# A change to a kernel

A Trainium2 kernel in raw Bass. Each change is traced through the code before it is run; then its result is given, and at the end why.

## The inputs

From the reference program:

~~~python
kernel_name = 'mk_adaln_d1_jaxref_r2_3463e7'
_drawn_inputs = setup_inputs
def setup_inputs(seed: int=0):
    np.random.seed(seed)
    _w = jnp.asarray
    def _L0_attn_setup():
        import jax, jax.numpy as jnp
        import numpy as np
        D_MODEL = 512
        N_HEAD = 16
        SEG = 128
        HEAD_DIM = D_MODEL // N_HEAD
        SCALE = 1.0 / HEAD_DIM ** 0.5
        key = jax.random.key(seed)
        ks = jax.random.split(key, 9)
        B, L, D = (4, 2048, D_MODEL)
        s = 1.0 / np.sqrt(D)
        x = jax.random.normal(ks[0], (B, L, D), dtype=jnp.float32)
        Wq = jax.random.uniform(ks[1], (D, D), jnp.float32, -s, s)
        bq = jax.random.uniform(ks[2], (D,), jnp.float32, -s, s)
        Wk = jax.random.uniform(ks[3], (D, D), jnp.float32, -s, s)
        bk = jax.random.uniform(ks[4], (D,), jnp.float32, -s, s)
        Wv = jax.random.uniform(ks[5], (D, D), jnp.float32, -s, s)
        bv = jax.random.uniform(ks[6], (D,), jnp.float32, -s, s)
        Wo = jax.random.uniform(ks[7], (D, D), jnp.float32, -s, s)
        bo = jax.random.uniform(ks[8], (D,), jnp.float32, -s, s)
        return {'x': x, 'Wq': Wq, 'bq': bq, 'Wk': Wk, 'bk': bk, 'Wv': Wv, 'bv': bv, 'Wo': Wo, 'bo': bo}
    _L0_attn_in = _L0_attn_setup()
    def _L0_ffn_setup():
        import jax, jax.numpy as jnp
        import numpy as np
        B, S, D, H, E = (8, 1024, 512, 2048, 16)
        key = jax.random.key(seed)
        ks = jax.random.split(key, 4)
        sd = 1.0 / np.sqrt(D).astype(np.float32)
        sh = 1.0 / np.sqrt(H).astype(np.float32)
        return {'x': jax.random.normal(ks[0], (B, S, D), jnp.float32), 'Wg': jax.random.normal(ks[1], (D, E), jnp.float32) * sd, 'bg': jnp.zeros((E,), jnp.float32), 'W1': jax.random.normal(ks[2], (E, D, H), jnp.float32) * sd, 'b1': jnp.zeros((E, H), jnp.float32), 'W2': jax.random.normal(ks[3], (E, H, D), jnp.float32) * sh, 'b2': jnp.zeros((E, D), jnp.float32)}
    _L0_ffn_in = _L0_ffn_setup()
    _L0_c = _w((lambda *s: np.random.randn(*s).astype(np.float32) * 0.05)(4, 512))
    _L0_wmod = _w((lambda *s: np.random.randn(*s).astype(np.float32) * 0.05)(512, 6 * 512) * 512 ** (-0.5))
    _d = {'L0_attn_x': _L0_attn_in['x'], 'L0_attn_Wq': _L0_attn_in['Wq'], 'L0_attn_bq': _L0_attn_in['bq'], 'L0_attn_Wk': _L0_attn_in['Wk'], 'L0_attn_bk': _L0_attn_in['bk'], 'L0_attn_Wv': _L0_attn_in['Wv'], 'L0_attn_bv': _L0_attn_in['bv'], 'L0_attn_Wo': _L0_attn_in['Wo'], 'L0_attn_bo': _L0_attn_in['bo'], 'L0_ffn_Wg': _L0_ffn_in['Wg'], 'L0_ffn_bg': _L0_ffn_in['bg'], 'L0_ffn_W1': _L0_ffn_in['W1'], 'L0_ffn_b1': _L0_ffn_in['b1'], 'L0_ffn_W2': _L0_ffn_in['W2'], 'L0_ffn_b2': _L0_ffn_in['b2'], 'L0_c': _L0_c, 'L0_wmod': _L0_wmod}
    _x0 = _d['L0_attn_x']
    _d['L0_attn_x'] = jax.random.normal(jax.random.fold_in(jax.random.key(seed), 1), (4, 2048, 512), dtype=_x0.dtype)
    del _x0
    return _d
def setup_inputs(seed=0):
    import zlib
    import numpy as np
    out = dict(_drawn_inputs(seed))
    spreads = {'L0_ffn_bg': (0.0, 0.466), 'L0_ffn_b1': (0.0, 0.8), 'L0_ffn_b2': (0.0, 0.8)}
    factors = {'L0_attn_bq': 25.503, 'L0_attn_bk': 64.0, 'L0_attn_bv': 6.748, 'L0_attn_bo': 7.74}
    for name, (base, spread) in spreads.items():
        noise = np.random.default_rng([zlib.crc32(name.encode()), seed]).standard_normal(out[name].shape)
        drawn = base * np.exp(spread * noise) if base else spread * noise
        out[name] = jnp.asarray(drawn.astype(out[name].dtype))
    for name, factor in factors.items():
        out[name] = (out[name] * factor).astype(out[name].dtype)
    return out
~~~

## The kernel

This version passes the check below. Parts that the changes do not touch are left out, as marked.

~~~python
from contextlib import ExitStack
import concourse.bass as bass
from concourse import mybir
F32 = mybir.dt.float32
F32R = mybir.dt.float32r
BF16 = mybir.dt.bfloat16
I32 = mybir.dt.int32
ACT = mybir.ActivationFunctionType
ALU = mybir.AluOpType
AX_X = mybir.AxisListType.X
P = 128
GS = 4
ROWS = GS * P
# ... lines 14 to 21 left out
class Group:
    def __init__(self, half, par):
        self.half, self.par, self.n = half, par, half * 2 + par
    def plus(self, k):
        q = self.par + k
        return Group(self.half + q // 2, q % 2)
def build_block(nc, x, wq, bq, wk, bk, wv, bv, wo, bo, wg, bg, w1, b1, w2, b2, cond, wmod, out):
    NBATCH, L, D = x.shape
    T = NBATCH * L
    KC = D // P
    NG = T // ROWS
    GPB = L // ROWS
    NSEG = T // P
    E = wg.shape[1]
    H = w1.shape[2]
    CAP = -(-T // E)
    HB = 512
    NB = H // HB
    HC = HB // P
    assert D == 512 and ROWS == 512 and CAP == ROWS and KC == 4 and HC == 4 and NSEG == 64 and NB % 2 == 0
    x_rows = x.rearrange("b l d -> (b l) d")
    out_rows = out.rearrange("b l d -> (b l) d")
# ... lines 44 to 50 stand in the diff
    limit = nc.sbuf_usable_end
    sizes = {F32: 4, F32R: 4, BF16: 2, I32: 4}
    cursor = [base]
    def at(name, shape, dt, offset):
# ... lines 55 to 59 left out
    def keep(name, shape, dt):
        t, end = at(name, shape, dt, cursor[0])
        cursor[0] = end + (-end) % 32
        return t
# ... lines 64 to 68 left out
    def over(start, *tensors):
        made = []
        for name, shape, dt in tensors:
            t, start = at(name, shape, dt, start)
            made.append(t)
        return made
    ident = keep("ident", [P, P], F32)
    tri = keep("tri", [P, P], BF16)
    ones = keep("ones", [P, P], BF16)
    seg_sel = keep("seg_sel", [P, GS, P], BF16)
    grows = [keep(f"grows{i}", [P, D], BF16) for i in range(2)]
    QUAD = P // KC
    wg_s = keep("wg_s", [P, KC, QUAD], F32)
    b1_col = keep("b1_col", [P, E * H // P], F32)
    tokids = keep("tokids", [P, NSEG], I32)
    eidx = keep("eidx", [P, GS, E], F32)
    bg_bc = keep("bg_bc", [P, E], F32)
    mod_col = keep("mod_col", [P, 2, KC, NBATCH], F32)
    u_col = keep("u_col", [P, KC], F32)
    bias_col = keep("bias_col", [P, 3 * KC], F32)
    qc_bc = keep("qc_bc", [P, NBATCH], F32)
    half_neg = keep("half_neg", [P, GS], F32)
    count = keep("count", [P, E], BF16)
    over_tile = keep("over_tile", [P, GS, GS - 1], F32)
    tile_ends = keep("tile_ends", [P, GS, GS - 1], F32)
    expert_rows = keep("expert_rows", [1, E + 1], I32)
    onehot = keep("onehot", [P, GS, E], BF16)
    lg, lg_d, lg_v, lg_e, lg_r = (keep(f"lg{i}", [P, GS, E], F32) for i in range(5))
    osum = keep("osum", [P, E], F32)
    per_tok = keep("per_tok", [P, 24, GS], F32)
    (LG_MX, V_MIN, RANK, OVER, SLOT_A, SLOT_B, TILE, LG_SUM, MX, MXC, NEGB, PSUMS, PREC, VE1, MN1, RS1, NR1,
     VE2, MN2, RS2, NR2, QC, QCS, QRAW) = (per_tok[:, i, :] for i in range(24))
    stats = [keep(f"stats{i}", [P, GS, 6], F32) for i in range(2)]
    mv = [keep(f"mv{i}", [P, GS, 2], F32) for i in range(2)]
    slot_i = [keep(f"slot_i{i}", [P, GS], I32) for i in range(2)]
    pay = [keep(f"pay{i}", [P, GS, 2], I32) for i in range(2)]
    sc_t = keep("sc_t", [P, KC, NBATCH], F32)
    bk_cols = keep("bk_cols", [P, KC, NBATCH], F32)
    q_const = keep("q_const", [P, 4], F32)
# ... lines 108 to 114 stand in the diff
    r_m, r_v, r_xa, r_ht, r_split, r_xr = (region(16) for _ in range(6))
    r_gt, r_u, r_h2, r_h2t, r_p = region(8), region(16), region(16), region(8), region(6)
    r_tab, r_raw0 = region(32), region(8)
    full = [P, KC, D]
    m_hi, m_lo = over(r_m, ("m_hi", full, F32R), ("m_lo", full, F32R))
    v_hi, v_lo = over(r_v, ("v_hi", full, F32R), ("v_lo", full, F32R))
    xa = over(r_xa, ("xa0", full, F32), ("xa1", full, F32))
    ht = over(r_ht, ("ht0", full, F32), ("ht1", full, F32))
    ht_hi, ht_lo = over(r_split, ("ht_hi", full, F32R), ("ht_lo", full, F32R))
    xr = over(r_xr, ("xr0", full, F32), ("xr1", full, F32))
    gt, = over(r_gt, ("gt", full, F32))
# ... lines 126 to 134 stand in the diff
    wv_s, wo_s = over(r_u, ("wv_s", full, F32), ("wo_s", full, F32))
    *m_f, g_u = over(cursor[0], *((f"m_f{c}", [P, D], F32) for c in range(KC - 1)), ("g_u", [NSEG, D], F32))
    wo_t, = over(r_h2t, ("wo_t", full, F32))
    vo_f, = over(r_raw0, ("vo_f", full, F32))
    wm_a, = over(r_xa + 8 * KB, ("wm_a", full, F32))
    wm_b, = over(r_ht + 8 * KB, ("wm_b", full, F32))
    wm_c, wm_d = over(r_xr, ("wm_c", full, F32), ("wm_d", full, F32))
    wm_s = [wm_a, wm_b, wm_d, wm_c, wm_b, wm_a]
    modr, sc_rows = over(r_h2, ("modr", [NBATCH, 7, D], F32), ("sc_rows", [NBATCH, D], F32))
    g_x, g_a, g_b = over(r_p, ("g_x", [NSEG, D], F32), ("g_a", [NSEG, D], F32), ("g_b", [NSEG, D], F32))
    b1_rows, bo_row, bqk, hg_t = over(r_tab, ("b1_rows", [P, 2, P], F32), ("bo_row", [1, D], F32),
                                      ("bqk", [NBATCH, 2, D], F32), ("hg_t", [P, KC, NSEG], F32))
    g_split, brow, u_row, gg_t = over(r_tab + 8 * KB, ("g_split", [NSEG, 3, D], BF16), ("brow", [P, D], F32),
                                      ("u_row", [1, D], F32), ("gg_t", [P, KC, NSEG], F32))
    sg, pg, pg_t, table_init, sc_tmp, bias_rows, g_c, m_f3 = over(
        r_tab + 16 * KB, ("sg", [NSEG, NSEG], F32), ("pg", [NSEG, P], F32),
        ("pg_t", [NSEG, NSEG], F32), ("table_init", [P, E * CAP // P, 2], I32),
        ("sc_tmp", [NBATCH, D], F32), ("bias_rows", [3 * KC, P], F32),
        ("g_c", [NSEG, D], F32), ("m_f3", [P, D], F32))
# ... lines 154 to 161 stand in the diff
    w2_hi[0], w2_lo[0] = over(r_split, ("w2_hi0", full, F32R), ("w2_lo0", full, F32R))
    w2_hi[1], w2_lo[1] = over(r_xr, ("w2_hi1", full, F32R), ("w2_lo1", full, F32R))
    h1_f, = over(r_ht + 8 * KB, ("h1_f", full, F32))
    xh, = over(r_gt, ("xh", full, F32))
    bt_hi, bt_lo = over(r_u, ("bt_hi", full, F32R), ("bt_lo", full, F32R))
    h1_hi, h1_lo = [None] * 2, [None] * 2
    h1_hi[0], h1_lo[0] = over(r_h2, ("h1_hi0", full, F32R), ("h1_lo0", full, F32R))
    xo, = over(r_h2t, ("xo", full, F32))
    b2_bc, table, tok_f, batch_f, gb_index = over(
        r_p, ("b2_bc", [P, D], F32), ("table", [P, E, GS, 2], I32), ("tok_f", [P, E * GS], F32),
        ("batch_f", [P, 4, E * GS], F32), ("gb_index", [P, E * GS], I32))
    h1_hi[1], h1_lo[1], gb_rows, yo = over(
        r_tab, ("h1_hi1", full, F32R), ("h1_lo1", full, F32R), ("gb_rows", full, F32),
        ("yo", full, F32))
# ... lines 176 to 179 left out
    y_bank, h_bank = banks[:4], banks[4:]
    def sem(name):
        return stack.enter_context(nc.semaphore(name))
# ... lines 183 to 188 stand in the diff
    wm_in = [sem(f"wm_in{i}") for i in range(6)]
    wg_in, bg_in, bo_in, bqk_in, b1_in = (sem(f"{k}_in") for k in ("wg", "bg", "bo", "bqk", "b1"))
    pro_full, pro_evac = sem("pro_full"), sem("pro_evac")
    sc_step, sc_exp, sc_ready = sem("sc_step"), sem("sc_exp"), sem("sc_ready")
    m_step, v_step, m_split, v_split = sem("m_step"), sem("v_step"), sem("m_split"), sem("v_split")
# ... lines 194 to 211 left out
    pt_full, pt_hi_done, pt_split, av_full, av_taken = (sem(k) for k in (
        "pt_full", "pt_hi_done", "pt_split", "av_full", "av_taken"))
    x2_ready, ln2_step, ln2_ready, ln2_rstd, xn2_done, h2_scaled, h2_ready = (sem(k) for k in (
# ... lines 215 to 229 stand in the diff
        "w1_hi_done", "w1_split", "w2_hi_done", "w2_split"))
    rows_cleared, xo_in, b2_in = sem("rows_cleared"), sem("xo_in"), sem("b2_in")
    xh_in = [sem(f"xh_in{j}") for j in range(GS)]
    bt_full, bt_hi_done, bt_split = sem("bt_full"), sem("bt_hi_done"), sem("bt_split")
# ... lines 234 to 236 left out
    sp_passed, pe_passed, act_passed, dve_passed, pool_passed = (sem(f"{k}_passed") for k in (
        "sp", "pe", "act", "dve", "pool"))
    def wait_past(eng, s, n):
        if not isinstance(n, int) or n > 0:
            eng.wait_ge(s, n)
    def stand_alone(eng, passed):
        eng.sem_inc(passed, 1)
# ... lines 244 to 247 left out
    def t1_bank(g, k):
        return t1_last if k == KC - 1 and not (isinstance(g.n, int) and g.n == 0) else big[k]
# ... lines 250 to 253 left out
    (MCH, SCT, BCOL, FIRST4, WOT, UCOL, MCOL, VCH, HGT, LATE4, GROWS, GGT, SG, BROW, PGT, TG, B1T,
# ... lines 255 to 257 left out
    def quadrant(q, j, rows):
        return pro_bank(q)[j * QUAD:j * QUAD + rows, :]
# ... lines 260 to 271 left out
    def _(sp):
        def w_rows(w):
            return w.rearrange("(c p) n -> p c n", p=P)
        def group_rows(rows, g):
            return rows[bass.ds(g.n * ROWS, ROWS), :].rearrange("(s p) d -> p s d", p=P)
        def load_x(g):
            sp.dma_start(xa[g.par][:], group_rows(x_rows, g)).then_inc(x_in[g.par], 16)
# ... lines 279 to 285 left out
        def load_wmod(m):
            sp.dma_start(wm_s[m][:], wmod[:, m * D:(m + 1) * D].rearrange("(c p) n -> p c n", p=P)) \
# ... lines 288 to 290 left out
        for i, b in enumerate((bq, bk)):
            sp.dma_start(bqk[:, i, :], b.rearrange("(a d) -> a d", a=1).to_broadcast([NBATCH, D])).then_inc(bqk_in, 16)
# ... lines 293 to 296 left out
        sp.dma_start(bg_bc[:], bg.rearrange("(a d) -> a d", a=1).to_broadcast([P, E])).then_inc(bg_in, 16)
# ... lines 298 to 310 left out
        def spread(row, n):
            return mod_dram[:, row, :].unsqueeze(0).to_broadcast([n, NBATCH, D])
        for b in range(NBATCH):
            seg = slice(b * (NSEG // NBATCH), (b + 1) * (NSEG // NBATCH))
            sp.dma_start(g_b[seg, :], mod_dram[b:b + 1, VC, :].to_broadcast([NSEG // NBATCH, D])).then_inc(vcg_in, 16)
            sp.dma_start(q_const_g[seg, :], qc_dram[b:b + 1, :].to_broadcast([NSEG // NBATCH, 1])).then_inc(qcg_in, 16)
        sp.dma_start(vc_tab[:], spread(VC, P)).then_inc(tab_in, 16)
        sp.dma_start(qc_bc[:], qc_dram.rearrange("b a -> a b").to_broadcast([P, NBATCH])).then_inc(qc_in, 16)
# ... lines 319 to 325 left out
        sp.wait_ge(pro_evac, PRO_END)
        sp.dma_start(ga_tab[:], spread(GA, P)).then_inc(late_tab_in, 16)
        sp.wait_ge(g_stored, 16)
# ... lines 329 to 335 stand in the diff
                load_x(i.plus(2))
            if cur:
                wait_past(sp, av_full, 4 * i.n - 4)
                sp.dma_start(grows[i.par][0:3 * GS, :], global_dram[bass.ds(i.n * 3 * GS, 3 * GS), :]) \
                    .then_inc(grows_in[i.par], 16)
                if not isinstance(i.n, int) or i.n >= 2:
                    sp.wait_ge(xn2_done, 4 * i.n - 4)
                    stand_alone(sp, sp_passed)
                    sp.wait_ge(x2_stored[i.par], 16 * i.half)
                sp.dma_start(xr[i.par][:], group_rows(x_rows, i)).then_inc(xr_in[i.par], 16)
            if prev:
# ... lines 347 to 361 stand in the diff
            sp.dma_start(raw[2 * par + 1][:], w2_block(n)).then_inc(w2_in[par], 16)
        w1_flat = w1.rearrange("e d h -> (e d) h")
        w2_flat = w2.rearrange("e h d -> (e h) d")
        def w1_block(n):
            e, b = n
            return w1_flat[bass.ds(e * D, D), b * HB:(b + 1) * HB].rearrange("(c p) h -> p c h", p=P)
        def w2_block(n):
            e, b = n
            return w2_flat[bass.ds(e * H + b * HB, HB), :].rearrange("(c p) d -> p c d", p=P)
        sp.wait_ge(s_full, NG)
        sp.wait_ge(qc_raw, 4 * NG)
# ... lines 373 to 381 stand in the diff
        sp.dma_start(b2_bc[:], b2[0:1, :].to_broadcast([P, D])).then_inc(b2_in, 16)
        def expert(e, first, last):
            for b in range(NB):
                n = e * NB + b
                ahead = (e, b + 2) if b + 2 < NB else (e + 1, b + 2 - NB)
                if not (last and b + 2 >= NB):
                    sp.wait_ge(w1_split, n + 1)
# ... lines 389 to 394 stand in the diff
                    sp.dma_start(b2_bc[:], b2[bass.ds(e, 1), :].to_broadcast([P, D])).then_inc(b2_in, 16)
        expert(0, True, False)
        with sp.Fori(1, E - 1) as e:
            expert(e, False, False)
        expert(E - 1, False, True)
        for par in range(2):
            sp.wait_ge(x2_stored[par], 16 * (NG // 2))
# ... lines 402 to 404 left out
    def _(pe):
        def product(q, last):
            last.then_inc(pro_full, 1)
        def bank_free(q):
            wait_past(pe, pro_evac, q - 7 if q < HGT else q - 3)
# ... lines 410 to 424 left out
        pe.wait_ge(pro_evac, BCOL + 1)
# ... lines 426 to 440 left out
        pe.wait_ge(pro_evac, FIRST4 + 1)
# ... lines 442 to 454 left out
        pe.wait_ge(pro_evac, WOT + KC)
# ... lines 456 to 481 left out
        pe.wait_ge(pro_evac, VCH + KC)
# ... lines 483 to 491 left out
        pe.wait_ge(pro_evac, HGT + 1)
        bank_free(GROWS)
        for k in range(KC):
            pe.matmul(pro_bank(GROWS)[0:NSEG, :], hg_t[:, k, :], m_f[k][:], start=(k == 0), stop=(k == KC - 1))
            last = pe.matmul(pro_bank(GROWS)[NSEG:2 * NSEG, :], hg_t[:, k, :], vo_f[:, k, :],
                             start=(k == 0), stop=(k == KC - 1))
        product(GROWS, last)
        pe.wait_ge(m_split, KC)
        g_tile(Group(0, 0), 0)
        pe.wait_ge(pro_evac, GROWS + 1)
# ... lines 502 to 506 left out
        pe.wait_ge(pro_evac, GGT + 1)
# ... lines 508 to 522 left out
        pe.wait_ge(pro_evac, PGT + 1)
# ... lines 524 to 531 left out
        pe.wait_ge(v_split, KC)
        pe.wait_ge(wg_in, 16)
        pe.wait_ge(made, POOL_MADE)
        def ranks(g):
# ... lines 536 to 538 left out
            pe.matmul(pos_bank[:, 0:GS * E].rearrange("p (s e) -> p s e", e=E), ones[:],
                      count[:].unsqueeze(1).to_broadcast([P, GS, E]), start=False, stop=False)
            for s in range(GS - 1):
                last = pe.matmul(pos_bank[:, (s + 1) * E:GS * E].rearrange("p (s e) -> p s e", e=E), ones[:],
                                 onehot[:, s:s + 1, :].to_broadcast([P, GS - 1 - s, E]),
                                 start=False, stop=(s == GS - 2))
            last.then_inc(pos_full, 1)
        def iteration(i, cur, prev, prev2, nxt, prev3):
            n = i.n
            p1, p2 = i.plus(-1), i.plus(-2)
            g_tiles = cur and not (isinstance(n, int) and n == 0)
            if g_tiles:
                g_tile(i, 0)
            if prev3:
                pe.wait_ge(parts_out, i.plus(-3).n + 1)
                if prev2:
                    pe.wait_ge(pt_split, p2.n + 1)
                stand_alone(pe, pe_passed)
                wait_past(pe, lg_step, i.plus(-3).n)
# ... lines 558 to 562 left out
            if prev2:
                pe.wait_ge(h2_ready, 4 * p2.n + 4)
                if not cur:
                    pe.wait_ge(u_split, 4 * NG)
                for k in range(KC):
                    if cur and k >= 2:
                        pe.wait_ge(gt_done, 4 * n + k - 1)
                    if prev and big[(k + 2) % 4] is s_bank:
                        pe.wait_ge(exp_done, 4 * p1.n + 4)
                    for s in range(GS):
                        last = pe.transpose(big[(k + 2) % 4][:, chunk(s)], h2[p2.par][:, s, chunk(k)], ident[:])
                    last.then_inc(h2t_full, 1)
            if prev3:
                ranks(i.plus(-3))
            if g_tiles:
                if prev2:
                    pe.wait_ge(h2t_done, 4 * p2.n + 1)
                g_tile(i, 2)
            if prev:
# ... lines 582 to 585 left out
            if g_tiles:
                if prev2:
                    pe.wait_ge(h2t_done, 4 * p2.n + 2)
                elif prev:
                    pe.wait_ge(exp_done, 4 * p1.n + 4)
                g_tile(i, 3)
            if prev:
                pe.wait_ge(u_split, 4 * p1.n + 4)
                pe.wait_ge(pt_split, p1.n + 1)
                pe.wait_ge(grows_in[p1.par], 16 * (p1.half + 1))
                if prev2:
                    pe.wait_ge(h2t_done, 4 * p2.n + 4)
                for s in range(GS):
                    if cur:
# ... lines 600 to 603 left out
            if cur:
                for s in range(GS):
                    if prev:
# ... lines 607 to 613 left out
            if prev2:
# ... lines 615 to 619 left out
            if cur and not g_tiles:
                pe.wait_ge(pro_evac, PRO_END)
# ... lines 622 to 645 left out
        def filled_tiles(rows, tile, passed_over=lambda: None, between=lambda: None):
# ... lines 647 to 656 left out
        def gathered_transpose(e, rows):
            wait_past(pe, relu_done, 4 * NB * e)
            def tile(j):
                pe.wait_ge(xh_in[j], 16 * (e + 1))
                for k in range(KC):
                    last = pe.transpose(h_bank[k][:, chunk(j)], xh[:, j, chunk(k)], ident[:])
                    if j == 0:
                        last.then_inc(bt_full, 1)
# ... lines 665 to 689 left out
        def results(e, b, rows, between=lambda: None):
# ... lines 691 to 708 left out
        def first_expert():
            rows = rows_of(0)
# ... lines 711 to 716 left out
        def expert(e):
            rows = rows_of(e)
# ... lines 719 to 734 left out
        pe.wait_ge(pos_full, NG)
        pe.wait_ge(route, RT * NG)
# ... lines 737 to 744 left out
    def _(act):
        def copy_out(q, dst, src, scale=1.0):
            act.wait_ge(pro_full, q + 1)
            act.activation(dst, src, ACT.Copy, scale=scale).then_inc(pro_evac, 1)
# ... lines 749 to 757 left out
        act.activation(bk_cols[:], pro_bank(BCOL)[:, KC:2 * KC].unsqueeze(2).to_broadcast([P, KC, NBATCH]),
                       ACT.Copy).then_inc(pro_evac, 1)
# ... lines 760 to 772 left out
        def modulate(g):
            for k in range(KC):
                act.wait_ge(t1_full, 4 * g.n + k + 1)
                act.wait_ge(pro_evac, MCOL + 1)
# ... lines 777 to 790 left out
        ins.then_inc(pro_evac, 1)
# ... lines 792 to 797 left out
        act.wait_ge(pro_full, GROWS + 1)
# ... lines 799 to 805 left out
        ins.then_inc(pro_evac, 1)
# ... lines 807 to 876 left out
        with act.Fori(2, NG // 2 - 1) as half:
            for par in range(2):
                iteration(Group(half, par), True, True, True, True, True)
        iteration(Group(NG // 2 - 1, 0), True, True, True, True, True)
        iteration(Group(NG // 2 - 1, 1), True, True, True, False, True)
        iteration(Group(NG // 2, 0), False, True, True, False, True)
        iteration(Group(NG // 2, 1), False, False, True, False, True)
        iteration(Group(NG // 2 + 1, 0), False, False, False, False, True)
        def w2_high(n, e, b):
            act.wait_ge(w2_in[b % 2], 16 * (NB // 2 * e + b // 2 + 1))
            results_done(act, e, b)
            act.activation(w2_hi[b % 2][:], raw[2 * (b % 2) + 1][:], ACT.Copy).then_inc(w2_hi_done, 1)
        def relu(e, b, j):
# ... lines 890 to 894 left out
            stand_alone(act, act_passed)
            bias = b1_col[:, bass.ds(e * (H // P) + b * HC + j, 1)]
            act.activation(h1_hi[b % 2][:, j, :], h_bank[j][:, :], ACT.Relu, bias=bias)
            act.activation(h1_f[:, j, :], h_bank[j][:, :], ACT.Relu, bias=bias).then_inc(relu_done, 1)
        def gate_rows(e):
            act.wait_ge(gate_ready, e + 1)
            act.wait_ge(gb_in, 16 * GS * (e + 1))
            for j in range(GS):
                act.activation(gb_rows[:, j, :], gb_rows[:, j, :], ACT.Copy, scale=gate_x[:, j:j + 1]) \
                    .then_inc(gb_gated, 1)
        def rows_high(e):
            for k in range(KC):
                act.wait_ge(bt_full, 4 * e + k + 1)
# ... lines 908 to 922 left out
        with act.Fori(1, E - 1) as e:
# ... lines 924 to 927 left out
    def _(dve):
# ... lines 929 to 947 left out
        def layer_stats(g, rows, step, ready, per_step, st, mvt, ve, mn, used, parts=P, segs=GS):
            used()
            for s in range(segs):
                dve.bn_stats(st[0:parts, s, :], rows[:, s, :]).then_inc(step, 1)
            dve.wait_ge(step, per_step * g + segs)
            stand_alone(dve, dve_passed)
# ... lines 954 to 958 left out
        def stats1(g):
            dve.wait_ge(x_in[g.par], 16 * (g.half + 1))
            layer_stats(g.n, xa[g.par], ln1_step, ln1_ready, 8, stats[0], mv[0], VE1, MN1,
                        lambda: wait_past(dve, xn_done, 4 * g.n))
        def split_weights(q, src, hi, lo, done, step):
            for c in range(KC):
                dve.wait_ge(pro_evac, q + c + 1)
# ... lines 966 to 971 left out
        layer_stats(0, g_x[:].unsqueeze(1), gsum_step, gsum_stats, 0, stats[1], mv[1], VE2, MN2, lambda: None, NSEG, 1)
# ... lines 973 to 977 left out
        dve.wait_ge(pro_evac, FIRST4 + 1)
# ... lines 979 to 992 left out
        split_weights(VCH, [vo_f[:, c, :] for c in range(KC)], v_hi, v_lo, v_split, v_step)
# ... lines 994 to 1007 left out
        dve.wait_ge(pro_evac, LATE4 + 1)
# ... lines 1009 to 1023 left out
        dve.wait_ge(pro_evac, BROW + 1)
        dve.wait_ge(bo_in, 16)
        dve.tensor_tensor(brow[0:1, :], brow[0:1, :], bo_row[:], ALU.add).then_inc(brow_ready, 1)
        dve.wait_ge(pro_evac, TG + 1)
# ... lines 1028 to 1034 left out
        dve.wait_ge(pro_evac, PRO_END)
# ... lines 1036 to 1039 left out
        def query_const(g):
            b = batch_of(g)
            for s in range(GS):
                if s > 0:
                    dve.wait_ge(qc_raw, 4 * g.n + s)
                dve.scalar_tensor_tensor(out=qc_junk, in0=xa[g.par][:, s, :], scalar=1.0,
                                         in1=vc_tab[:, bass.ds(b, 1), :].rearrange("p b d -> p (b d)"), op0=ALU.mult,
                                         op1=ALU.mult, accum_out=QRAW[:, s:s + 1]).then_inc(qc_raw, 1)
            dve.wait_ge(qc_raw, 4 * g.n + 4)
            dve.tensor_scalar(QCS2[g.par], QRAW, qc_bc[:, bass.ds(b, 1)], SCALE, ALU.add, ALU.mult) \
# ... lines 1050 to 1052 left out
        def route_logits(g):
# ... lines 1054 to 1058 left out
            dve.tensor_tensor(lg[:], lg[:], bg_bc[:].unsqueeze(1).to_broadcast(tok4), ALU.add).then_inc(route, 1)
# ... lines 1060 to 1062 left out
            dve.tensor_tensor(lg_d[:], lg[:], LG_MX.unsqueeze(2).to_broadcast(tok4), ALU.subtract).then_inc(route, 1)
# ... lines 1064 to 1069 left out
            dve.tensor_tensor(onehot[:], lg_v[:], V_MIN.unsqueeze(2).to_broadcast(tok4), ALU.is_equal) \
                .then_inc(route, 1)
        def route_slots(g):
# ... lines 1073 to 1080 left out
            dve.tensor_scalar(OVER, RANK, float(CAP), float(NO_TOKEN), ALU.is_ge, ALU.mult).then_inc(route, 1)
            dve.tensor_tensor(over_tile[:], RANK.unsqueeze(2).to_broadcast([P, GS, GS - 1]), tile_ends[:], ALU.is_ge) \
# ... lines 1083 to 1089 left out
            dve.scalar_tensor_tensor(out=SLOT_B, in0=V_MIN, scalar=float(CAP), in1=SLOT_A, op0=ALU.mult, op1=ALU.add) \
                .then_inc(route, 1)
            dve.wait_ge(route, r + 13)
            dve.scalar_tensor_tensor(out=SLOT_A, in0=TILE, scalar=1.0 - GS * P, in1=SLOT_B, op0=ALU.mult, op1=ALU.add) \
# ... lines 1094 to 1099 stand in the diff
            dve.tensor_tensor(count[:], count[:], osum[:], ALU.add).then_inc(route, 1)
            dve.wait_ge(route_exp, g.n + 1)
            dve.reduce_sum(LG_SUM, lg_e[:], AX_X).then_inc(route, 1)
            dve.wait_ge(route, r + 18)
            dve.reciprocal(pay[g.par][:, :, 1].bitcast(F32), LG_SUM).then_inc(route, 1)
            dve.tensor_copy(pay[g.par][:, :, 0], tokids[:, bass.ds(g.n * GS, GS)]).then_inc(route, 1)
        def iteration(i, cur, prev, prev2, nxt, prev3):
            n = i.n
            p1, p2, p3 = i.plus(-1), i.plus(-2), i.plus(-3)
            if prev:
# ... lines 1110 to 1117 left out
            if prev3:
                route_logits(p3)
            if prev:
# ... lines 1121 to 1123 left out
                dve.tensor_tensor(prob[:], prob[:], PREC.unsqueeze(2).to_broadcast([P, GS, P]), ALU.mult) \
                    .then_inc(prob_ready, 1)
            if nxt:
                stats1(i.plus(1))
            if prev:
# ... lines 1129 to 1131 left out
            if prev3:
                route_slots(p3)
            if prev:
# ... lines 1135 to 1141 stand in the diff
                    dve.tensor_tensor(h2[p1.par][:, s, :], big[s][:, :],
                                      ga_tab[:, bass.ds(batch_of(p1), 1), :].rearrange("p b d -> p (b d)"), ALU.mult) \
                        .then_inc(av_taken, 1)
                    dve.wait_ge(av_taken, 4 * p1.n + s + 1)
                    dve.tensor_tensor(xr[p1.par][:, s, :], xr[p1.par][:, s, :], h2[p1.par][:, s, :], ALU.add) \
# ... lines 1147 to 1150 left out
            if prev and not cur:
                for s in range(LAST_POOL_SEG):
                    rows = h2[p1.par][:, s, :]
                    dve.wait_ge(xn2_done, 4 * p1.n + s + 1)
                    dve.tensor_tensor(rows, rows, cb_tab[:, batch_of(p1), :], ALU.mult).then_inc(last_scaled, 1)
                    dve.wait_ge(last_scaled, s + 1)
                    dve.tensor_tensor(rows, rows, sb_tab[:, batch_of(p1), :], ALU.add).then_inc(h2_ready, 1)
            if cur:
# ... lines 1159 to 1164 left out
            if nxt:
                split_rows(i.plus(1))
        def split_w1(n, e, b):
            dve.wait_ge(w1_in[b % 2], 16 * (NB // 2 * e + b // 2 + 1))
            wait_past(dve, h1_full, 4 * n - 4)
            dve.tensor_copy(w1_hi[b % 2][:], raw[2 * (b % 2)][:]).then_inc(w1_hi_done, 1)
            dve.wait_ge(w1_hi_done, n + 1)
            dve.tensor_tensor(w1_lo[b % 2][:], raw[2 * (b % 2)][:], w1_hi[b % 2][:].bitcast(F32), ALU.subtract) \
# ... lines 1173 to 1179 left out
        with dve.Fori(3, NG // 2 - 1) as half:
            for par in range(2):
                iteration(Group(half, par), True, True, True, True, True)
        iteration(Group(NG // 2 - 1, 0), True, True, True, True, True)
        iteration(Group(NG // 2 - 1, 1), True, True, True, False, True)
        iteration(Group(NG // 2, 0), False, True, True, False, True)
        iteration(Group(NG // 2, 1), False, False, True, False, True)
        iteration(Group(NG // 2 + 1, 0), False, False, False, False, True)
        def w2_low(n, b):
            dve.wait_ge(w2_hi_done, n + 1)
            dve.tensor_tensor(w2_lo[b % 2][:], raw[2 * (b % 2) + 1][:], w2_hi[b % 2][:].bitcast(F32), ALU.subtract) \
# ... lines 1191 to 1198 left out
        def rows_low(e):
            for k in range(KC):
                dve.wait_ge(bt_hi_done, 4 * e + k + 1)
                dve.tensor_tensor(bt_lo[:, k, :], h_bank[k][:, :], bt_hi[:, k, :].bitcast(F32), ALU.subtract) \
                    .then_inc(bt_split, 1)
        def result_rows(e, finish=False):
            if finish:
                dve.wait_ge(gb_gated, 4 * e + GS)
                dve.wait_ge(xo_in, 16 * GS * (e + 1))
            for i in range(GS):
# ... lines 1209 to 1214 left out
                if finish:
                    dve.wait_ge(y_taken, q + 1)
                    dve.tensor_tensor(yo[:, j, :], yo[:, j, :], gb_rows[:, j, :], ALU.mult).then_inc(y_scaled, 1)
                    dve.wait_ge(y_scaled, q + 1)
# ... lines 1219 to 1229 stand in the diff
        for b in range(2, NBATCH + 1):
            dve.wait_ge(index_step, b)
            dve.scalar_tensor_tensor(out=batch_f[:, b - 1, :], in0=tok_f[:], scalar=float(L * b),
                                     in1=batch_f[:, b - 2, :], op0=ALU.is_ge, op1=ALU.add).then_inc(index_step, 1)
        dve.wait_ge(index_step, NBATCH + 1)
# ... lines 1235 to 1251 stand in the diff
                elif not last:
                    split_w1(n + 1, e + 1, 0)
                for j in range(1, HC):
# ... lines 1255 to 1258 left out
                if b == 2:
                    if not first:
                        for j in range(GS):
                            dve.wait_ge(y_sent[j], 16 * e)
                        dve.wait_ge(gb_gated, 4 * e)
                        stand_alone(dve, dve_passed)
                    dve.tensor_copy(tok_x[:], tok[:, bass.ds(GS * e, GS), 0]).then_inc(tok_x_ready, 1)
                    dve.tensor_copy(tok_g[:], gb_index[:, bass.ds(GS * e, GS)]).then_inc(tok_x_ready, 1)
                    dve.tensor_copy(gate_x[:], tok[:, bass.ds(GS * e, GS), 1].bitcast(F32)).then_inc(gate_ready, 1)
            if not last:
                rows_low(e + 1)
        expert(0, True, False)
        expert(1, False, False)
        with dve.Fori(2, E - 1) as e:
# ... lines 1273 to 1276 left out
    def _(pool):
# ... lines 1278 to 1305 left out
        def normalise1(g):
            inverse_root(g.n, ln1_ready, ln1_rstd, VE1, MN1, RS1, NR1)
            pool.wait_ge(ln1_rstd, 2 * g.n + 2)
            stand_alone(pool, pool_passed)
            for s in range(GS):
                pool.tensor_scalar(xa[g.par][:, s, :], xa[g.par][:, s, :], RS1[:, s:s + 1], NR1[:, s:s + 1], ALU.mult,
                                   ALU.add).then_inc(xn_done, 1)
# ... lines 1313 to 1318 stand in the diff
                           pattern=[[-(NSEG // NBATCH), NBATCH], [0, NSEG // NBATCH]], channel_multiplier=1) \
            .then_inc(gsum_masked, 1)
        pool.wait_ge(gsum_masked, 1)
# ... lines 1322 to 1341 stand in the diff
                    pool.wait_ge(late_tab_in, 48)
                last_group = isinstance(p1.n, int) and p1.n == NG - 1
                first_seg = LAST_POOL_SEG if last_group else 0
                for s in range(first_seg, GS):
                    rows = h2[p1.par][:, s, :]
                    pool.wait_ge(xn2_done, 4 * p1.n + s + 1)
                    stand_alone(pool, pool_passed)
                    pool.tensor_tensor(rows, rows, cb_tab[:, bass.ds(b, 1), :].rearrange("p b d -> p (b d)"), ALU.mult) \
                        .then_inc(h2_scaled, 1)
                    pool.wait_ge(h2_scaled, 4 * p1.n + s + 1 - first_seg)
# ... lines 1352 to 1357 stand in the diff
        iteration(Group(1, 1), True, True, True)
        with pool.Fori(2, NG // 2 - 1) as half:
            for par in range(2):
# ... lines 1361 to 1379 stand in the diff
            stand_alone(pool, pool_passed)
            gather(gb_rows, mod_dram.rearrange("b r d -> (b r) d"), tok_g, gb_in, NBATCH * 7)
            gather(xo, out_rows, tok_x, xo_in)
        def finish_rows(e):
            pool.wait_ge(xo_in, 16 * GS * (e + 1))
            for i in range(GS):
                q, j = 4 * e + i, GS - 1 - i
                if not (isinstance(e, int) and e == E - 1):
                    pool.wait_ge(gb_gated, 4 * e + j + 1)
# ... lines 1389 to 1392 left out
                pool.wait_ge(y_ready, q + 1)
                stand_alone(pool, pool_passed)
                pool.indirect_dma_start(out=out_rows, out_offset=bass.IndirectOffsetOnAxis(tok_x[:, j:j + 1], 0),
# ... lines 1396 to 1410 stand in the diff
        gather_x(E - 1)
        finish_rows(E - 1)
    stack.close()
# ... lines 1414 to 1416 left out
def kernel(**inputs):
# ... lines 1418 to 1423 left out
    for name in _INS:
        a = _np.ascontiguousarray(inputs[name])
        arrays[f"in_{name}_dram"] = a
        args.append(nc.dram_tensor(f"in_{name}_dram", a.shape, _mybir.dt.from_np(a.dtype), kind="ExternalInput").ap())
    shape = inputs["L0_attn_x"].shape
    out = nc.dram_tensor("out_0_dram", shape, _mybir.dt.float32, kind="ExternalOutput").ap()
# ... lines 1430 to 1432 left out
~~~

## The check

Each version is built for the chip and then run in the instruction-level simulator with its race detector on. The run must end, and the outputs must be finite and agree with the reference within bounds. A version can fail by a data race, a semaphore race, a deadlock, NaN or inf, wrong values, a read of memory that it has not written, or a refusal by the build. The simulator fills memory that was never written with NaN and refuses most reads of bytes that still belong to an earlier tile.

## Change 1, to the kernel above

~~~diff
--- before.py
+++ after.py
@@ -44,7 +44,7 @@
     mod_dram = nc.dram_tensor("mod_rows", (NBATCH, 7, D), F32, kind="Internal").ap()
     qc_dram = nc.dram_tensor("query_consts", (NBATCH, 1), F32, kind="Internal").ap()
     global_dram = nc.dram_tensor("global_rows", (NSEG * 3, D), BF16, kind="Internal").ap()
-    h2_dram = nc.dram_tensor("h2_rows", (T, D), F32, kind="Internal").ap()
+    slot_dram = nc.dram_tensor("slot_rows", (E * CAP, D), F32, kind="Internal").ap()
     table_dram = nc.dram_tensor("slot_table", (E * CAP, 2), I32, kind="Internal").ap()
     KB = 1024
     base = nc.sbuf_base + (-nc.sbuf_base) % 64
@@ -108,7 +108,6 @@
     q_const_g = keep("q_const_g", [NSEG, 1], F32)
     bv_pad = keep("bv_pad", [P, KC, QUAD], F32)
     quad_sum = keep("quad_sum", [P, NSEG], F32)
-    tok_h = keep("tok_h", [P, GS], I32)
     tok_x = keep("tok_x", [P, GS], I32)
     tok_g = keep("tok_g", [P, GS], I32)
     gate_x = keep("gate_x", [P, GS], F32)
@@ -126,9 +125,11 @@
     u_hi, u_lo = over(r_u, ("u_hi", full, F32R), ("u_lo", full, F32R))
     h2 = over(r_h2, ("h2_0", full, F32), ("h2_1", full, F32))
     h2t, = over(r_h2t, ("h2t", full, F32))
+    stage, = over(r_raw0, ("stage", full, F32))
     seg_sq = [P, GS, P]
     prob, pt_hi, pt_lo = over(r_p, ("prob", seg_sq, F32), ("pt_hi", seg_sq, F32R), ("pt_lo", seg_sq, F32R))
     logit_parts, = over(cursor[0], ("logit_parts", [P, ROWS], F32))
+    no_rows, = over(r_raw0, ("no_rows", [P, D], F32))
     batch_rows = [P, NBATCH, D]
     ga_tab, cb_tab, sb_tab, vc_tab = over(r_tab, *((f"{k}_tab", batch_rows, F32) for k in ("ga", "cb", "sb", "vc")))
     wq_s, wk_s = over(r_xr, ("wq_s", full, F32), ("wk_s", full, F32))
@@ -154,8 +155,8 @@
     m_f.append(m_f3)
     qc_junk = prob[:].rearrange("p s t -> p (s t)")
     QCS2 = [QC, QCS]
-    raw = over(r_raw0, ("raw0", full, F32)) + over(r_xa, ("raw1", full, F32), ("raw2", full, F32)) \
-        + over(r_ht, ("raw3", full, F32))
+    raw = over(r_xa, ("raw0", full, F32), ("raw1", full, F32)) + over(r_ht, ("raw2", full, F32)) \
+        + over(r_raw0, ("raw3", full, F32))
     w1_hi, w1_lo, w2_hi, w2_lo = [None] * 2, [None] * 2, [None] * 2, [None] * 2
     w1_hi[0], w1_lo[0] = over(r_m, ("w1_hi0", full, F32R), ("w1_lo0", full, F32R))
     w1_hi[1], w1_lo[1] = over(r_v, ("w1_hi1", full, F32R), ("w1_lo1", full, F32R))
@@ -183,6 +184,7 @@
     made = sem("made")
     ident_made = sem("ident_made")
     init_made = sem("init_made")
+    no_rows_made, slots_cleared = sem("no_rows_made"), sem("slots_cleared")
     wg_cleared = sem("wg_cleared")
     cond_in, bias_in, wv_in, wo_in, summ_in = (sem(f"{k}_in") for k in ("cond", "bias", "wv", "wo", "summ"))
     wqk_in = [sem(f"wqk_in{k}") for k in range(KC)]
@@ -215,15 +217,16 @@
         "x2_ready", "ln2_step", "ln2_ready", "ln2_rstd", "xn2_done", "h2_scaled", "h2_ready"))
     last_scaled = sem("last_scaled")
     x2_stored = [sem(f"x2_stored{i}") for i in range(2)]
-    h2_stored = [sem(f"h2_stored{i}") for i in range(2)]
+    h2_staged = [sem(f"h2_staged{i}") for i in range(2)]
     h2t_full, h2t_done, parts_full, parts_out, lg_full = (sem(k) for k in (
         "h2t_full", "h2t_done", "parts_full", "parts_out", "lg_full"))
     lg_step = sem("lg_step")
     route, route_exp, pos_full = (sem(k) for k in ("route", "route_exp", "pos_full"))
     scattered = [sem(f"scattered{i}") for i in range(2)]
+    rows_sent = [sem(f"rows_sent{i}") for i in range(2)]
     count_full, rows_counted = sem("count_full"), sem("rows_counted")
-    table_in, index_step, tok_h_ready, tok_x_ready, gate_ready, gb_in, gb_gated = (sem(k) for k in (
-        "table_in", "index_step", "tok_h_ready", "tok_x_ready", "gate_ready", "gb_in", "gb_gated"))
+    table_in, index_step, tok_x_ready, gate_ready, gb_in, gb_gated = (sem(k) for k in (
+        "table_in", "index_step", "tok_x_ready", "gate_ready", "gb_in", "gb_gated"))
     w1_in = [sem(f"w1_in{i}") for i in range(2)]
     w2_in = [sem(f"w2_in{i}") for i in range(2)]
     w1_hi_done, w1_split, w2_hi_done, w2_split = (sem(k) for k in (
@@ -329,7 +332,12 @@
         sp.dma_start(cb_tab[:], spread(CB, P)).then_inc(late_tab_in, 16)
         sp.wait_ge(table_cleared, 16)
         sp.dma_start(sb_tab[:], spread(SB, P)).then_inc(late_tab_in, 16)
-        def iteration(i, cur, prev, load2):
+        def clear_slots(quarter):
+            rows = slot_dram.rearrange("(q p a) d -> q p a d", q=4, p=P)[quarter]
+            sp.dma_start(rows, no_rows[:].unsqueeze(1).to_broadcast([P, E * CAP // P // 4, D])) \
+                .then_inc(slots_cleared, 16)
+        sp.wait_ge(no_rows_made, 1)
+        def iteration(i, cur, prev, prev2, load2):
             if load2:
                 sp.wait_ge(t1_full, 4 * i.n + 4)
                 sp.wait_ge(qc_raw, 4 * i.n + 4)
@@ -347,15 +355,28 @@
                 g = i.plus(-1)
                 sp.wait_ge(x2_ready, 4 * g.n + 4)
                 sp.dma_start(group_rows(out_rows, g), xr[g.par][:]).then_inc(x2_stored[g.par], 16)
+            if prev2:
+                if isinstance(i.n, int) and i.n == 2:
+                    sp.wait_ge(slots_cleared, 16 * 4)
+                g, before = i.plus(-2), i.plus(-3)
+                if not isinstance(i.n, int) or i.n >= 3:
+                    sp.wait_ge(rows_sent[before.par], 16 * GS * (before.half + 1))
                 sp.wait_ge(h2_ready, 4 * g.n + 4)
-                sp.dma_start(group_rows(h2_dram, g), h2[g.par][:]).then_inc(h2_stored[g.par], 16)
-        iteration(Group(0, 0), True, False, True)
-        iteration(Group(0, 1), True, True, True)
-        with sp.Fori(1, NG // 2 - 1) as half:
+                stand_alone(sp, sp_passed)
+                sp.dma_start(stage[:], h2[g.par][:]).then_inc(h2_staged[g.par], 16)
+        iteration(Group(0, 0), True, False, False, True)
+        clear_slots(0)
+        clear_slots(1)
+        iteration(Group(0, 1), True, True, False, True)
+        clear_slots(2)
+        clear_slots(3)
+        iteration(Group(1, 0), True, True, True, True)
+        iteration(Group(1, 1), True, True, True, True)
+        with sp.Fori(2, NG // 2 - 1) as half:
             for par in range(2):
-                iteration(Group(half, par), True, True, True)
+                iteration(Group(half, par), True, True, True, True)
         for n in range(NG - 2, NG):
-            iteration(Group(n // 2, n % 2), True, True, False)
+            iteration(Group(n // 2, n % 2), True, True, True, False)
         def load_w1(n, par):
             sp.dma_start(raw[2 * par][:], w1_block(n)).then_inc(w1_in[par], 16)
         def load_w2(n, par):
@@ -373,9 +394,16 @@
         load_w1((0, 0), 0)
         load_w2((0, 0), 0)
         load_w1((0, 1), 1)
+        iteration(Group(NG // 2, 0), False, True, False, False)
+        sp.wait_ge(rows_sent[1], 16 * GS * (NG // 2 - 1))
         load_w2((0, 1), 1)
-        iteration(Group(NG // 2, 0), False, True, False)
-        sp.wait_ge(h2_ready, 4 * NG)
+        def load_xh(e):
+            rows = slot_dram[bass.ds(e * CAP, CAP), :].rearrange("(p j) d -> p j d", j=GS)
+            for j in range(GS - 1, -1, -1):
+                sp.dma_start(xh[:, j, :], rows[:, j, :]).then_inc(xh_in[j], 16)
+        for par in range(2):
+            sp.wait_ge(rows_sent[par], 16 * GS * (NG // 2))
+        load_xh(0)
         for par in range(2):
             sp.wait_ge(scattered[par], 16 * GS * (NG // 2))
         sp.dma_start(table[:], table_dram.rearrange("(e p j) c -> p e j c", p=P, j=GS)).then_inc(table_in, 16)
@@ -389,6 +417,10 @@
                     load_w1(ahead, b % 2)
                     sp.wait_ge(w2_split, n + 1)
                     load_w2(ahead, b % 2)
+                if b == 0 and not last:
+                    sp.wait_ge(bt_full, 4 * e + 4)
+                    stand_alone(sp, sp_passed)
+                    load_xh(e + 1)
                 if b == 1 and not first:
                     sp.wait_ge(y_taken, 4 * e)
                     stand_alone(sp, sp_passed)
@@ -1094,6 +1126,7 @@
                 .then_inc(route, 1)
             dve.wait_ge(route, r + 14)
             wait_past(dve, scattered[g.par], 16 * GS * g.half)
+            wait_past(dve, rows_sent[g.par], 16 * GS * g.half)
             dve.tensor_scalar(slot_i[g.par][:], SLOT_A, float(E * CAP), None, ALU.add).then_inc(route, 1)
             dve.tensor_reduce(osum[:], onehot[:].rearrange("p s e -> p e s"), AX_X, ALU.add).then_inc(route, 1)
             dve.wait_ge(route, r + 16)
@@ -1135,7 +1168,7 @@
                 if isinstance(n, int) and n == 1:
                     dve.wait_ge(late_tab_in, 48)
                 if not isinstance(n, int) or n >= 3:
-                    dve.wait_ge(h2_stored[p1.par], 16 * p1.half)
+                    dve.wait_ge(h2_staged[p1.par], 16 * p1.half)
                 dve.wait_ge(xr_in[p1.par], 16 * (p1.half + 1))
                 for s in range(GS):
                     dve.wait_ge(av_full, 4 * p1.n + s + 1)
@@ -1219,11 +1252,11 @@
                     dve.tensor_tensor(yo[:, j, :], yo[:, j, :], xo[:, j, :], ALU.add).then_inc(y_ready, 1)
         dve.wait_ge(count_full, 1)
         dve.tensor_copy(expert_rows[:, 0:E], pos_bank[0:1, 0:E]).then_inc(rows_counted, 1)
-        dve.memset(xh[:], 0.0).then_inc(rows_cleared, 1)
+        dve.wait_ge(rows_sent[(NG - 1) % 2], 16 * GS * (NG // 2))
         split_w1(0, 0, 0)
+        rows_low(0)
         dve.wait_ge(table_in, 16)
         tok = table[:].rearrange("p e j c -> p (e j) c")
-        dve.tensor_copy(tok_h[:], tok[:, 0:GS, 0]).then_inc(tok_h_ready, 1)
         dve.tensor_copy(tok_f[:], tok[:, :, 0]).then_inc(index_step, 1)
         dve.wait_ge(index_step, 1)
         dve.tensor_scalar(batch_f[:, 0, :], tok_f[:], float(L), None, ALU.is_ge).then_inc(index_step, 1)
@@ -1235,17 +1268,11 @@
         dve.tensor_scalar(gb_index[:], batch_f[:, NBATCH - 1, :], 7.0, float(GB), ALU.mult, ALU.add) \
             .then_inc(index_step, 1)
         dve.wait_ge(index_step, NBATCH + 2)
-        rows_low(0)
         dve.memset(xo[:], 0.0).then_inc(rows_cleared, 1)
         dve.memset(gb_rows[:], 0.0).then_inc(rows_cleared, 1)
         def expert(e, first, last):
             for b in range(NB):
                 n = NB * e + b
-                if b == 0 and not last:
-                    for j in range(GS):
-                        dve.wait_ge(xh_in[j], 16 * (e + 1))
-                    stand_alone(dve, dve_passed)
-                    dve.tensor_copy(tok_h[:], tok[:, bass.ds(GS * (e + 1), GS), 0]).then_inc(tok_h_ready, 1)
                 split_hidden(e, b, 0)
                 if b + 1 < NB:
                     split_w1(n + 1, e, b + 1)
@@ -1313,6 +1340,8 @@
         normalise1(Group(0, 0))
         pool.wait_ge(table_cleared, 16)
         inverse_root(0, gsum_stats, gsum_rstd, VE2, MN2, RS2, NR2, NSEG, 1)
+        pool.wait_ge(pro_evac, GROWS + 1)
+        pool.memset(no_rows[:], 0.0).then_inc(no_rows_made, 1)
         pool.wait_ge(pro_evac, SG + 1)
         blocks = sg[:].rearrange("p (b r) -> p b r", b=NBATCH)
         pool.affine_select(out=blocks, in_=blocks, compare_op=ALU.is_ge, fill=FAR_BELOW, base=0,
@@ -1322,20 +1351,31 @@
         pool.affine_select(out=blocks, in_=blocks, compare_op=ALU.is_ge, fill=FAR_BELOW, base=NSEG // NBATCH - 1,
                            pattern=[[NSEG // NBATCH, NBATCH], [0, NSEG // NBATCH]], channel_multiplier=-1) \
             .then_inc(gsum_masked, 1)
-        def scatter(g):
+        def send_rows(g):
+            late = isinstance(g.n, int) and g.n >= NG - 2
             pool.wait_ge(route, RT * g.n + RT)
+            if late:
+                pool.wait_ge(h2_ready, 4 * g.n + 4)
+            else:
+                pool.wait_ge(h2_staged[g.par], 16 * (g.half + 1))
             stand_alone(pool, pool_passed)
+            rows = h2[g.par] if late else stage
+            for s in range(GS):
+                pool.indirect_dma_start(out=slot_dram, out_offset=bass.IndirectOffsetOnAxis(slot_i[g.par][:, s:s + 1], 0),
+                                        in_=rows[:, s, :], in_offset=None, bounds_check=E * CAP - 1,
+                                        oob_is_err=False).then_inc(rows_sent[g.par], 16)
+        def send_tokens(g):
             for s in range(GS):
                 pool.indirect_dma_start(out=table_dram, out_offset=bass.IndirectOffsetOnAxis(slot_i[g.par][:, s:s + 1], 0),
                                         in_=pay[g.par][:, s, :], in_offset=None, bounds_check=E * CAP - 1,
                                         oob_is_err=False).then_inc(scattered[g.par], 16)
-        def iteration(i, prev, nxt, prev3):
+        def iteration(i, prev, nxt, prev3, tokens=(-3,), rows_first=False):
             p1 = i.plus(-1)
             b = batch_of(p1)
             if nxt:
                 normalise1(i.plus(1))
-            if prev3:
-                scatter(i.plus(-3))
+            if prev3 and rows_first:
+                send_rows(i.plus(-3))
             if prev:
                 inverse_root(p1.n, ln2_ready, ln2_rstd, VE2, MN2, RS2, NR2)
                 if isinstance(i.n, int) and i.n == 1:
@@ -1352,6 +1392,11 @@
                     stand_alone(pool, pool_passed)
                     pool.tensor_tensor(rows, rows, sb_tab[:, bass.ds(b, 1), :].rearrange("p b d -> p (b d)"), ALU.add) \
                         .then_inc(h2_ready, 1)
+            if prev3 and not rows_first:
+                send_rows(i.plus(-3))
+            if prev3:
+                for k in tokens:
+                    send_tokens(i.plus(k))
         iteration(Group(0, 0), False, True, False)
         iteration(Group(0, 1), True, True, False)
         iteration(Group(1, 0), True, True, False)
@@ -1361,19 +1406,14 @@
                 iteration(Group(half, par), True, True, True)
         iteration(Group(NG // 2 - 1, 0), True, True, True)
         iteration(Group(NG // 2 - 1, 1), True, False, True)
-        iteration(Group(NG // 2, 0), True, False, True)
-        iteration(Group(NG // 2, 1), False, False, True)
-        iteration(Group(NG // 2 + 1, 0), False, False, True)
+        iteration(Group(NG // 2, 0), True, False, True, rows_first=True)
+        iteration(Group(NG // 2, 1), False, False, True, ())
+        iteration(Group(NG // 2 + 1, 0), False, False, True, (-4, -3))
         def gather(rows, source, tokens, done, n=T):
             for j in range(GS - 1, -1, -1):
                 pool.indirect_dma_start(out=rows[:, j, :], out_offset=None, in_=source,
                                         in_offset=bass.IndirectOffsetOnAxis(tokens[:, j:j + 1], 0), bounds_check=n - 1,
                                         oob_is_err=False).then_inc(done[j] if isinstance(done, list) else done, 16)
-        def gather_h(e):
-            wait_past(pool, bt_full, 4 * e)
-            pool.wait_ge(tok_h_ready, e + 1)
-            stand_alone(pool, pool_passed)
-            gather(xh, h2_dram, tok_h, xh_in)
         def gather_x(e):
             pool.wait_ge(tok_x_ready, 2 * e + 2)
             wait_past(pool, y_scaled, 4 * e)
@@ -1396,15 +1436,10 @@
                                         in_=yo[:, j, :], in_offset=None, bounds_check=T - 1, oob_is_err=False) \
                     .then_inc(y_sent[j], 16)
         for par in range(2):
-            pool.wait_ge(h2_stored[par], 16 * (NG // 2))
             pool.wait_ge(x2_stored[par], 16 * (NG // 2))
-        pool.wait_ge(rows_cleared, 1)
-        gather_h(0)
-        gather_h(1)
-        pool.wait_ge(rows_cleared, 3)
+        pool.wait_ge(rows_cleared, 2)
         gather_x(0)
         with pool.Fori(1, E - 1) as e:
-            gather_h(e + 1)
             finish_rows(e - 1)
             gather_x(e)
         finish_rows(E - 2)
~~~

### Trace

1. The hunks, in order.
- `h2_dram` becomes `slot_dram` [E*CAP, D]. `tok_h` is dropped.
- `stage` (8 KiB) and `no_rows` (2 KiB) go on `r_raw0`. `raw0..raw3` move to xa0, xa1, ht0 and `r_raw0`.
- New semaphores are `no_rows_made`, `slots_cleared`, `h2_staged` and `rows_sent`.
- SP gains `clear_slots`, stages group n-2 into `stage`, delays `load_w2((0,1),1)`, and adds `load_xh`.
- DVE gets `rows_sent` waits and `rows_low(0)` earlier. It loses the xh memset, the `tok_h` copies and their `xh_in` waits.
- Pool gets the `no_rows` memset, `send_rows`/`send_tokens` and a new schedule. It loses `gather_h`, and `rows_cleared` goes from 3 to 2.

2. Clearing slots. The view `"(q p a) d"` with q=4, p=128 gives a=16, and `E * CAP // P // 4` = 8192/128/4 = 16. Shapes match, and a DMA source may repeat. The four quarters are disjoint and cover all 8192 rows, so no slot stays NaN. SP waits `no_rows_made` 1 first, and at i.n == 2 it waits `slots_cleared` 64 before overwriting `r_raw0` with `stage`. Pool scatters only after `h2_staged`, hence after the clears.

3. Does the memset of `no_rows` hit live `vo_f`? It overwrites `vo_f[:, 0, :]`. PE reads that chunk in the GROWS product, and Pool waits `pro_evac, GROWS + 1`, which closes PE. DVE also reads it in `split_weights(VCH, ...)`. The ordering of that DVE split before the GROWS evacuation rests on what HGT and LATE4 need from DVE, and those lines are left out. It stays open and nothing printed shows a race.

4. Staging slots, n = 2. SP waits `h2_ready` 4 for group 0, then copies h2[0]. At n = 3, before = group 0, so it waits `rows_sent[0]` ≥ 64. Pool iteration 3 issues `send_rows(0)`, which waits `h2_staged[0]` 16, met by SP iteration 2. For a middle n = 8, SP stages group 6 after `rows_sent[1]` ≥ 64*3, which is groups 1, 3 and 5; 5 is n-3. Right.

5. Is there a cycle? SP iteration n ends on Pool iteration n. That needs DVE iteration n (route of n-3, x2 of n-1), which needs `h2_staged` of n-3 from SP n-1, `xr_in` and `grows_in` of n-1, and x of n+1 loaded in SP n-1. All come from SP iterations no later than n-1, or from the part of n before the staging. No cycle.

6. Reuse of h2. DVE at iteration n writes h2[p1.par] after `h2_staged` ≥ 16*p1.half. For n = 3, p1 = 2 needs 16, which is group 0 staged. For n = 16, p1 = 15 needs 112, the seventh odd group, 13, staged in SP 15. The condition `n >= 3` matches.

7. Tail. SP stages 12 at n = 14 and 13 at n = 15. Iteration 16 has prev2 False, and `g` is set in its `prev` block. Pool 16 sends 13 from `stage`. Pool 17 and 18 have `late` true for 14 and 15 and read h2[0] and h2[1] after `h2_ready` 60 and 64. Then `load_w2((0,1),1)` fills `r_raw0` after `rows_sent[1]` ≥ 64*7, so through group 13. The stage is free.

8. Can `h2_ready` 60 be met by DVE's increments for group 15? Those wait on `xn2_done` of group 15, which rests on Pool's `inverse_root` of that group, issued after its group 14 additions. Pool itself waits only in iteration 17. The count is sound so far as the printed lines show.

9. Slot indices and payload. `slot_i[g.par]` is rewritten after both `scattered` and `rows_sent` reach 64*half. For group 15 that is 448 on each: tokens 13 go in Pool 16 and rows 13 in Pool 16. Group 14 uses tokens 12 from Pool 15. Tokens 14 move to iteration 18, and group 15 has the other parity, so its payload stays. Totals reach 512 on each parity, matching SP's waits.

10. raw addresses. xa0 and xa1 are loaded after `s_full` NG and `qc_raw` 4*NG, as is ht0. The same three regions were filled at this point before, only by other names. `h1_f` sits at `r_ht + 8 * KB`, clear of raw2.

11. xh. It overlays `gt`. SP has passed `s_full` NG, so the matmuls that read `gt` are over. The memset is no longer needed, since every slot row is cleared or sent. `"(p j) d -> p j d"` matches `SLOT_A = TILE * (1 - GS*P) + SLOT_B`, with stride 4 in rank and offset by tile. SP waits all `rows_sent`, so h1 over `r_h2` is written only after the late sends: the chain is xh_in[0], PE, ACT.

12. `load_xh(e + 1)` waits `bt_full` 4e+4, raised by tile 0 transposes. The loads run j = 3 down to 0, which fits tile 0 as the last. The removed DVE waits covered all four `xh_in[j]`. Now only PE's `pe.wait_ge(xh_in[j], ...)` inside `tile(j)` remains. If PE passes over an empty tile 3 of expert e, is the DMA of e+1 to `xh[:, 3, :]` ordered after that of e? The Trainium skill's DMA page says that DMAs on one queue do not order writes. The body of `filled_tiles` and what runs on a passed tile are left out, so this is a real doubt but not shown. Values stay right, since a whole expert's work lies between.

13. DVE tail. `rows_sent[1]` ≥ 512 before `split_w1` needs Pool's send of 15, which waits on DVE's route of 15, already done. `rows_low(0)` needs SP's `load_xh(0)`, which waits only on `rows_sent`, not on the table. No cycle. `rows_cleared` now has two increments and Pool waits 2. Pool's later index reads are `tok_x` and `tok_g`, whose waits remain.

14. Space. `stage` exactly fills 8 KiB of `r_raw0`, and `keep` shrinks. The scatter from SBUF rows with `bounds_check` has the form already used for the table.

15. Weighing. Staging, late sends and semaphore totals all count out. Two doubts remain, both resting on unseen lines: DVE's split of `vo_f` against the memset, and a skipped tile's xh load against the next one. Either would be a data race. The riskiest new access is the reuse of `stage`, closed by the `rows_sent[before.par]` wait. The forecast is a pass.

Verdict before the run: it passes the check (chance of passing: 73 in 100).

### Result

The version failed with a data race.

~~~text
RaceCondition: Single-core race (core 0)
WRITE(no_rows_117) without proper synchronization with prior op READ(vo_f_131) which is DVE instruction #46, but this WRITE is only synchronized with DVE instructions through #44.
Prior Instruction I-6466 : DVE TensorTensor wait:S[v_step]>=1 out=[dt.float32r@v_lo_97_set:[[2048, 128], [1, 512]]] in=[dt.float32@vo_f_131_set:[[2048, 128], [1, 512]], dt.float32@v_hi_96_set:[[2048, 128], [1, 512]]] op=AluOpType.subtract  update:S[v_split]++1
Current Instruction I-8601 :  PL Memset wait:S[pro_evac]>=20 out=[dt.float32@no_rows_117_set:[[512, 128], [1, 512]]] mode=Const constant=0  update:S[no_rows_made]++1
~~~

## Trying a fix

Step 3 left this open. Pool's memset of `no_rows` waits `pro_evac` 20, covering DVE only through #44; DVE #46 still reads `vo_f` and signals by `v_split`, so Pool must wait for that. Step 12's doubt is similar: `load_xh` lacks waits on the earlier `xh_in` loads.

~~~diff
--- before.py
+++ after.py
@@ -420,4 +420,6 @@
                 if b == 0 and not last:
                     sp.wait_ge(bt_full, 4 * e + 4)
+                    for j in range(GS):
+                        sp.wait_ge(xh_in[j], 16 * (e + 1))
                     stand_alone(sp, sp_passed)
                     load_xh(e + 1)
@@ -1342,4 +1344,6 @@
         inverse_root(0, gsum_stats, gsum_rstd, VE2, MN2, RS2, NR2, NSEG, 1)
         pool.wait_ge(pro_evac, GROWS + 1)
+        pool.wait_ge(v_split, KC)
+        stand_alone(pool, pool_passed)
         pool.memset(no_rows[:], 0.0).then_inc(no_rows_made, 1)
         pool.wait_ge(pro_evac, SG + 1)
~~~

`v_split` reaches KC after the last `vo_f` read of the split, and that split likely needs nothing that Pool issues later, so no cycle arises. The `xh_in` waits count loads that SP has already issued and restore the order the removed DVE waits gave when tile 3 is passed over. Remaining risk: another left-out reader of `vo_f`, or a tail fault in the late sends that the first race hid. Chance of passing: 72 in 100.

The patched version passed the check.

The run confirms that the `v_split` wait cures the reported race; the patched version was not run on a chip. KC also waits for three chunks that `no_rows` does not touch. The `xh_in` waits rest on left-out lines: no run tested them alone, and they may only repeat order that PE already gives. The staging scheme is kept whole.

## Why change 1 failed

A wait orders only what comes before the increments that it counts, as the message and the code show. Before the change, the first refill of `r_raw0` stood behind `sp.wait_ge(s_full, NG)`, likely ordered through PE's own `pe.wait_ge(v_split, KC)`. A chip is exposed too (not run): the Trainium skill's overview calls unsynchronised access a real hazard. Zeros read there would leave `v_lo` as minus `v_hi`.

The trace in hindsight. Step 3 found the exact bytes, both engines and the instruction, then stopped at "nothing printed shows a race". It left open whether the evacuation of GROWS depends on DVE's split.

The printed code pointed the other way. The GROWS product reads `vo_f[:, k, :]` directly, not `v_hi` or `v_lo`. `bank_free(GROWS)` waits only on `pro_evac`. PE's `pe.wait_ge(v_split, KC)` stands after the `PGT + 1` wait, well past GROWS. On DVE, `split_weights(VCH, ...)` follows the `FIRST4 + 1` wait and signals `v_split`, which no printed Pool line waited on. The open question should have set the verdict; step 15 listed it and still forecast a pass. Step 15 also called the reuse of `stage` the riskiest new access, while the run failed at the write of `no_rows`.

The pass of the patched version leaves step 12's doubt over a skipped tile undecided. The patched version orders each `load_xh(e + 1)` after the loads of expert e, but in the same patch, so the pass does not show whether the order was missing. The step's "Values stay right, since a whole expert's work lies between" is no proof, because elapsed work alone does not order these two loads. The counts in steps 4, 6, 7 and 9 hold on recount.

To carry over. When a new buffer is laid over a region that an earlier tensor still uses, list every engine that reads or writes the old tensor and find what orders each one's last access before the new write, directly or through a chain of waits. A count that proves one reader is done covers another reader only if that one's last read is itself ordered before the increments counted.
